# A change to a kernel

A Trainium2 kernel in raw Bass for eight cores. Each change is traced through the code before it is run; then its result is given, and at the end why.

## The inputs

From the reference program:

~~~python
kernel_name = 'mk_adj_ffn_d1_adj_r2_69e2d6'
~~~

The reference program's inputs, by name, type and shape, before any split over the cores:

~~~text
x: float32 [8, 1024, 256]
adj: int32 [8, 1024, 1024]
L0_gnn_attn_w: float32 [3, 512]
L0_gnn_attn_b: float32 [3]
L0_gnn_W1: float32 [3, 256, 1024]
L0_gnn_b1: float32 [3, 1024]
L0_gnn_W2: float32 [3, 1024, 256]
L0_gnn_b2: float32 [3, 256]
L0_gnn_g1: float32 [3, 256]
L0_gnn_beta1: float32 [3, 256]
L0_gnn_g2: float32 [3, 256]
L0_gnn_beta2: float32 [3, 256]
L0_ffn_ln_g: float32 [256]
L0_ffn_ln_b: float32 [256]
L0_ffn_attn_w: float32 [256, 256]
L0_ffn_attn_b: float32 [256]
L0_ffn_gate_w: float32 [8, 256]
L0_ffn_fc1_w: float32 [8, 1024, 256]
L0_ffn_fc1_b: float32 [8, 1024]
L0_ffn_fc2_w: float32 [8, 256, 1024]
L0_ffn_fc2_b: float32 [8, 256]
L0_ffn_next_w: float32 [256, 256]
L0_ffn_next_b: float32 [256]
~~~

## The kernel

This version passes the check below. Parts that the changes do not touch are left out, as marked.

~~~python
from contextlib import ExitStack
import concourse.bass as bass
from concourse import mybir
P = 128
F32 = mybir.dt.float32
BF16 = mybir.dt.bfloat16
F16 = mybir.dt.float16
I32 = mybir.dt.int32
ALU = mybir.AluOpType
ACT = mybir.ActivationFunctionType
CORES = 8
EPS = 1e-5
SLOPE = 0.2
NOT_NBR = 2.0 ** 100
LEAST = -(2.0 ** 120)
W_SCALE, IN_SCALE = 2.0 ** 8, 2.0 ** 4
def adj_ffn_kernel(nc, x, adj, attn_rows, attn_b, w1, w2, bias1, b2_rows, rows, norm_cols, ffn_cols, out_cols,
                   attn_w, next_w, eye, out):
    N, D = x.shape
    NT = N // P
    L = attn_rows.shape[0]
# ... lines 22 to 25 left out
    UR = 4
    U = UR * P
    HALVES = NT // UR
# ... lines 29 to 35 left out
    with ExitStack() as ctx:
        def sb(name, shape, dt=F32):
            return ctx.enter_context(nc.sbuf_tensor(name, shape, dt))
        def sem(name):
            return ctx.enter_context(nc.semaphore(name))
        X = sb("X", [P, NT, D + 1])
        nbr = sb("nbr", [P, NT, N], BF16)
# ... lines 43 to 51 left out
        row_s = sb("row_s", [P, L, 4, D])
        attn_row = sb("attn_row", [P, L, 2, D])
# ... lines 54 to 56 left out
        ident = sb("ident", [P, P])
# ... lines 58 to 63 left out
        attn_bias = sb("attn_bias", [P, L])
        k_dot = sb("k_dot", [P, L, 2])
        neg_sum = sb("neg_sum", [P, L, 2])
        s_raw = sb("s_raw", [P, NT, 2])
# ... lines 68 to 80 left out
        near_sum = sb("near_sum", [P, UR, D + 1])
        factor = sb("factor", [P, UR])
        rden = sb("rden", [P, NT])
        NORMS = 4
        stats = sb("stats", [P, NORMS, NT, 6])
        mv = sb("mv", [P, NORMS, NT, 2])
        var_e = sb("var_e", [P, NORMS, NT])
        rstd = sb("rstd", [P, NORMS, NT])
        shift = sb("shift", [P, NORMS, NT])
        neg_half = sb("neg_half", [P, NT])
        eps_row = sb("eps_row", [P, NT])
        act_tick = sb("act_tick", [P, 1])
# ... lines 93 to 98 stand in the diff
        late = prob_words[:, NT * U:2 * NT * U].rearrange("p (s d u) -> p s d u", d=KD, u=U)
# ... lines 100 to 105 stand in the diff
        agg = [ctx.enter_context(nc.psum_tensor(f"agg{i}", [P, 512], F32)) for i in range(UR)]
        ff = [ctx.enter_context(nc.psum_tensor(f"ff{i}", [P, 512], F32)) for i in range(2)]
        work = [ctx.enter_context(nc.psum_tensor(f"work{i}", [P, 512], F32)) for i in range(2)]
        s_bank = (agg[2], work[1])
        g_bank = (ff[0], work[0])
        h_bank = ff[1]
        near_g_bank, near_h_bank = work[0], agg[0]
        turn_bank = ((agg[2], agg[3]), (agg[0], agg[1]))
        sum_bank = (agg, (ff[0], ff[1], agg[0], agg[1]))
        def hid_bank(u, k):
            if u < GNN:
                return ((work[0], work[1], agg[2], agg[3]), (work[0], agg[0], agg[1], work[1]))[u % HALVES][k % HID_BANKS]
            return ((work[0], work[1], agg[2], agg[3]), (work[0], work[1], agg[0], agg[1]))[u - GNN][k % HID_BANKS]
        def nbr_bank(it):
# ... lines 120 to 126 stand in the diff
        chunk_in = [sem(f"chunk_in{i}") for i in range(W_BUFS)]
        xin_loaded = sem("xin_loaded")
        stored = sem("stored")
        ident_ready = sem("ident_ready")
        norm_consts = sem("norm_consts")
# ... lines 132 to 138 stand in the diff
        nbrt_ready = sem("nbrt_ready")
        var_ready = [sem(f"var_ready{i}") for i in range(NORMS + 1)]
        rstd_ready = [sem(f"rstd_ready{i}") for i in range(NORMS + 1)]
        shift_ready = [sem(f"shift_ready{i}") for i in range(NORMS + 1)]
        START = NORMS
        xn_ready = [sem(f"xn_ready{i}") for i in range(HALVES)]
        s_ready = sem("s_ready")
        s_done = sem("s_done")
        s_copied = sem("s_copied")
        cols_ready = sem("cols_ready")
        guard_ready = sem("guard_ready")
# ... lines 150 to 192 left out
        table_loaded = sem("table_loaded")
        dve_step = sem("dve_step")
# ... lines 195 to 201 left out
        def masks_before(u, t, by_dve):
            by = lambda v, n: sum((i in DVE_MASKS[v]) == by_dve for i in range(n))
            return sum(by(v, NT) for v in range(u)) + by(u, t + 1)
# ... lines 205 to 212 stand in the diff
                s, i = divmod(c, CHUNKS)
                if c >= W_BUFS:
                    sp.wait_ge(w_split, c - W_BUFS + 1)
                if i < W1_CHUNKS:
                    k = W_CHUNK // HID
                    src = w1[s].rearrange("(k p) n -> p k n", p=P)[:, i * k:(i + 1) * k]
                else:
# ... lines 220 to 233 stand in the diff
            for dst, src in ((bias1s[:], bias1), (norm_col[:], norm_cols), (ffn_col[:], ffn_cols), (out_col[:], out_cols),
                             (attn_row[:, 1:L], attn_rows[1:L].partition_broadcast(P)),
                             (attn_ws[:], attn_w.rearrange("(k p) n -> p k n", p=P)),
                             (next_ws[:], next_w.rearrange("(k p) n -> p k n", p=P))):
                sp.dma_start(dst, src).then_inc(consts_in, 16)
# ... lines 239 to 245 stand in the diff
                for i, (a, b) in enumerate(OUT_COLS[f]):
                    for n in range(KD):
                        sp.wait_ge(out_ready, (f + i) * KD + n + 1)
                        sp.dma_start(out[n, :, f * U + a:f * U + b], oT[:, f, n, a:b]).then_inc(stored, 16)
            sp.wait_ge(stored, (1 + HALVES) * KD * 16)
        @block.gpsimd
        def _(pool):
            steps = [0]
            def step(ins):
                steps[0] += 1
                ins.then_inc(pool_step, 1)
                pool.wait_ge(pool_step, steps[0])
            def power(kind, a, b, count):
                which = kind % NORMS
                pool.wait_ge(var_ready[kind], count)
                step(pool.tensor_tensor(var_e[:, which, a:b], mv[:, which, a:b, 1], eps_row[:, a:b], ALU.add))
                pool.tensor_tensor(rstd[:, which, a:b], var_e[:, which, a:b], neg_half[:, a:b], ALU.pow)\
                    .then_inc(rstd_ready[kind], 1)
            def own_edge(it):
                pool.wait_ge(nbr_made, it + 1)
                own = nbr[:, it, it * P:(it + 1) * P]
                pool.tensor_tensor(own, own, off_diag[:], ALU.mult).then_inc(nbr_ready, 1)
            def mask(u, t):
                l, half = divmod(u, HALVES)
# ... lines 270 to 274 left out
                pool.tensor_tensor(prob[:, 1 - half, t], prob[:, 1 - half, t], nbr_t[:, t, half * U:(half + 1) * U], ALU.subtract)\
                    .then_inc(masked, 1)
            def add_b2(u, r):
                l, half = divmod(u, HALVES)
                t = half * UR + r
                pool.wait_ge(turn_done, (u + 1) * KD)
                step(pool.tensor_tensor(h[:, t], h[:, t], row_s[:, l, 0], ALU.mult))
                pool.tensor_tensor(h[:, t], h[:, t], row_s[:, l, 1], ALU.add).then_inc(eb_ready, 1)
            def affine(u, r):
                l, half = divmod(u, HALVES)
                t = half * UR + r
                pool.wait_ge(z_ready, u * UR + r + 1)
                step(pool.tensor_tensor(X[:, t, 0:D], h[:, t], row_s[:, l, 2], ALU.mult))
                pool.tensor_tensor(X[:, t, 0:D], X[:, t, 0:D], row_s[:, l, 3] if l < L - 1 else x_in[:, t], ALU.add)\
                    .then_inc(x_ready, 1)
            pool.memset(neg_half[:], -0.5).then_inc(norm_consts, 1)
# ... lines 291 to 318 stand in the diff
                for r in range(UR):
                    power(0, r, r + 1, A * UR + r + 1)
# ... lines 321 to 331 stand in the diff
                    add_b2(B, r)
                for half in range(HALVES):
                    u, t0 = HALVES * l + half, half * UR
                    if l < L - 1 and half:
                        for do, r in ((power, 0), (mask, 0), (power, 1), (affine, 0), (power, 2), (mask, 1), (power, 3), (mask, 2),
                                      (affine, 1), (affine, 2), (mask, 3), (affine, 3)):
                            if do is power:
                                power(1, t0 + r, t0 + r + 1, u * UR + r + 1)
                            else:
                                do(u if do is affine else u + 1, r)
                    elif half == 0:
                        for r in range(UR + 1):
                            if r < UR:
                                power(1, t0 + r, t0 + r + 1, u * UR + r + 1)
# ... lines 346 to 359 left out
        def _(dve):
# ... lines 361 to 363 left out
            def step(ins):
                steps[0] += 1
                ins.then_inc(dve_step, 1)
                return steps[0]
            def need(n):
                dve.wait_ge(dve_step, n)
            def reduce(in0, in1, op0, op1, start, accum):
                junks[0] += 1
                slot = junks[0] % 2
                if junk_steps[slot]:
                    need(junk_steps[slot])
                n = in0.shape[-1]
                junk_steps[slot] = step(dve.tensor_tensor_reduce(junk[:, slot, 0:n], in0, in1, 1.0, start, op0, op1, accum))
                return junk_steps[slot]
            def ask_rstd(kind, t, src, done=True):
                which = kind % NORMS
                need(step(dve.bn_stats(stats[:, which, t], src)))
                ins = dve.bn_aggr(mv[:, which, t], stats[:, which, t])
                if done:
                    ins.then_inc(var_ready[kind], 1)
            def make_shift(kind, a, b):
# ... lines 385 to 393 stand in the diff
                step(dve.scalar_tensor_tensor(s8[:, a:b], s_ij[:, a:b, 1], 1.0 - SLOPE, zero_row[:, a:b], ALU.mult, ALU.add))
                step(dve.scalar_tensor_tensor(s2[:, a:b], s_ij[:, a:b, 1], SLOPE, zero_row[:, a:b], ALU.mult, ALU.add))
                dve.scalar_tensor_tensor(c8[:, a:b], s_ij[:, a:b, 0], attn_bias[:, l:l + 1], rise_row[:, a:b], ALU.add, ALU.mult)\
                    .then_inc(cols_ready, 1)
# ... lines 398 to 406 stand in the diff
                    need(first_max[it])
                n = reduce(s_row, nbr[:, it, half * U:(half + 1) * U], ALU.subtract, ALU.max,
                           u_half[:, 0, it:it + 1] if half else LEAST, u_half[:, half, it:it + 1])
                if not half:
                    first_max[it] = n
            first_max = [0] * NT
            LATE_ROWS = (range(UR, NT), range(UR + 2, NT), range(UR + 2, NT))
            def make_guard(a, b, um, g, h, done):
                c = c8[:, a:b]
                need(steps[0])
                step(dve.scalar_tensor_tensor(g_part[:, a:b], um, -SLOPE, c, ALU.mult, ALU.add))
                need(step(dve.scalar_tensor_tensor(h_part[:, a:b], um, -1.0, c, ALU.mult, ALU.subtract)))
                step(dve.scalar_tensor_tensor(g, um, -1.0, g_part[:, a:b], ALU.mult, ALU.min))
                dve.scalar_tensor_tensor(h, um, -SLOPE, h_part[:, a:b], ALU.mult, ALU.min).then_inc(done, 1)
            def guard(u):
                a, b = u % HALVES * UR, (u % HALVES + 1) * UR
                dve.wait_ge(cols_ready, u + 1)
                make_guard(a, b, u_half[:, 1, a:b], G[:, a:b], H[:, a:b], guard_ready)
                if u >= HALVES and u % HALVES == 0:
                    need(steps[0])
                    dve.tensor_tensor(G_drop[:], G[:, a:b], near_G[:], ALU.subtract).then_inc(drop_ready, 1)
            def guard_near(l):
                dve.wait_ge(cols_ready, l * HALVES + 1)
                make_guard(0, UR, u_half[:, 0, 0:UR], near_G[:], near_H[:], near_guard)
            def scores(u, t):
                l, half = divmod(u, HALVES)
                bank = g_bank[half]
                if l and half == 0 and t < UR:
                    bank = near_g_bank
                    if t == 0:
                        dve.wait_ge(near_bcast, l)
                        dve.wait_ge(near_h_copied, l)
                        dve.wait_ge(cols_ready, l * HALVES + 1)
                elif t == (UR if l and half == 0 else 0):
                    dve.wait_ge(bcast_done, u + 1)
                    dve.wait_ge(h_copied, u + 1)
                    dve.wait_ge(cols_ready, (l + 1) * HALVES if u else 1)
                if u == 0 and t == UR:
                    dve.wait_ge(cols_ready, HALVES)
                dve.scalar_tensor_tensor(prob[:, 1 - half, t], bank[:, 0:U], s8[:, t:t + 1], H_row[:, half], ALU.add, ALU.max)\
                    .then_inc(t_ready, 1)
                if t in DVE_MASKS[u]:
                    if u < HALVES:
                        dve.wait_ge(nbrt_ready, (half + 1) * UR)
                    dve.wait_ge(t_ready, u * NT + t + 1)
                    dve.tensor_tensor(prob[:, 1 - half, t], prob[:, 1 - half, t], nbr_t[:, t, half * U:(half + 1) * U], ALU.subtract)\
                        .then_inc(dve_masked, 1)
            def first_sums(u, rows):
                l, half = divmod(u, HALVES)
                near = l and half == 0
                done = {}
                for r in rows:
                    dve.wait_ge(agg_done, u * UR + r + 1)
                    if near:
                        dve.wait_ge(near_moved, (l - 1) * UR + r + 1)
# ... lines 462 to 469 stand in the diff
                    if near:
                        need(done[r])
                    done[r] = step(dve.reciprocal(rden[:, tile[r]:tile[r] + 1], sums[r][:, D:D + 1]))
                for r in rows:
                    need(done[r])
                    dve.scalar_tensor_tensor(h[:, tile[r]], sums[r][:, 0:D], rden[:, tile[r]:tile[r] + 1], X[:, tile[r], 0:D],
                                             ALU.mult, ALU.add).then_inc(agg_moved, 1)
                for r in rows:
                    dve.wait_ge(agg_moved, u * UR + r + 1)
                    done[r] = step(dve.bn_stats(stats[:, 0, tile[r]], h[:, tile[r]]))
                for r in rows:
                    need(done[r])
                    dve.bn_aggr(mv[:, 0, tile[r]], stats[:, 0, tile[r]]).then_inc(var_ready[0], 1)
            def first_shift(u, r):
                dve.wait_ge(rstd_ready[0], u * UR + r + 1)
                t = u % HALVES * UR + r
                make_shift(0, t, t + 1)
            def turned_low(u, d):
                l, half = divmod(u, HALVES)
                dve.wait_ge(hT_high, u * KD + d + 1)
                dve.tensor_tensor(inT[:, half, 1, d], turn_bank[half][d][:, 0:U], inT[:, half, 0, d], ALU.subtract).then_inc(hT_low, 1)
            def hidden_low(u, k):
                dve.wait_ge(hid_high, u * KH + k + 1)
                dve.tensor_tensor(hid[:, k, 1], hid_bank(u, k)[:, 0:U], hid[:, k, 0], ALU.subtract).then_inc(hid_low, 1)
            def split_low(c):
                s, i = divmod(c, CHUNKS)
                w, i = divmod(i, W1_CHUNKS)
# ... lines 497 to 499 left out
                dve.scalar_tensor_tensor(low, chunk[:, c % W_BUFS], W_SCALE, high, ALU.mult, ALU.subtract).then_inc(w_split, 1)
            def second_sum(u, r):
                l, half = divmod(u, HALVES)
# ... lines 503 to 508 left out
            def second_stats(u, r):
# ... lines 510 to 516 left out
                dve.bn_aggr(mv[:, 1, t], stats[:, 1, t]).then_inc(var_ready[1], 1)
# ... lines 518 to 521 left out
            def second_shift(u, r):
# ... lines 523 to 526 left out
                dve.wait_ge(rstd_ready[1], u * UR + r + 1)
# ... lines 528 to 531 left out
            def front_stats(f, r):
                dve.wait_ge(x_ready, (GNN - HALVES + f) * UR + r + 1)
                ask_rstd(2, f * UR + r, X[:, f * UR + r, 0:D])
            def front_first(f, r):
                t = f * UR + r
                dve.wait_ge(rstd_ready[2], t + 1)
                dve.tensor_scalar(h[:, t], X[:, t, 0:D], mv[:, 2, t, 0:1], rstd[:, 2, t:t + 1], ALU.subtract, ALU.mult)\
# ... lines 539 to 541 left out
            def front_shift(f, r):
                t = f * UR + r
                dve.wait_ge(rstd_ready[3], t + 1)
                make_shift(3, t, t + 1)
            def front_second(f, r):
                t = f * UR + r
                dve.wait_ge(rstd_ready[3], t + 1)
                dve.tensor_scalar(z2[:, t], h[:, t], mv[:, 3, t, 0:1], rstd[:, 3, t:t + 1], ALU.subtract, ALU.mult)\
                    .then_inc(front_ready, 1)
            def attention_out(f):
                for d in range(KD):
                    dve.wait_ge(attn_done, f * KD + d + 1)
                    dve.wait_ge(front_moved, f * 3 * KD + d + 1)
                    n = step(dve.scalar_tensor_tensor(xfT[:, d], work[d][:, 0:U], ffn_col[:, 2, d:d + 1], xfT[:, d],
                                                      ALU.add, ALU.add))
                    need(n)
                    need(step(dve.tensor_scalar(inT[:, f, 0, d], xfT[:, d], IN_SCALE, None, ALU.mult)))
                    dve.scalar_tensor_tensor(inT[:, f, 1, d], xfT[:, d], IN_SCALE, inT[:, f, 0, d], ALU.mult, ALU.subtract)\
                        .then_inc(xa_split, 1)
            def output(f):
                dve.wait_ge(front_moved, (f + 1) * 3 * KD)
                for i, (a, b) in enumerate(OUT_COLS[f]):
                    for n in range(KD):
                        dve.wait_ge(o_gelu, (f + i) * KD + n + 1)
# ... lines 566 to 571 stand in the diff
                    need(steps[0])
                    step(dve.tensor_tensor(attn_bias[:, 1:L], attn_bias[:, 1:L], k_dot[:, 1:L, 0], ALU.add))
                if part == 1:
                    for i in range(1, L):
                        for w in range(2):
                            step(dve.tensor_tensor(attn_row[:, i, w], attn_row[:, i, w], row_s[:, i - 1, 2], ALU.mult))
                if part == 2:
                    need(steps[0])
                    step(dve.tensor_reduce(neg_sum[:, 1:L], attn_row[:, 1:L], mybir.AxisListType.X, ALU.add))
                if part == 3:
                    need(steps[0])
                    step(dve.tensor_tensor(attn_bias[:, 1:L], attn_bias[:, 1:L], k_dot[:, 1:L, 1], ALU.add))
# ... lines 584 to 590 stand in the diff
                                                   ALU.mult, ALU.subtract)))
                dve.wait_ge(rstd_ready[START], HALVES)
                return dve.scalar_tensor_tensor(s_ij[:, a:b, w], s_mid[:, a:b, w], -1.0, rstd[:, 0, a:b], ALU.mult, ALU.mult)
# ... lines 594 to 605 stand in the diff
                ins.then_inc(var_ready[START], 1)
                if half == 0:
                    dve.wait_ge(attn_row_in, 16)
                    step(dve.tensor_reduce(neg_sum[:, 0:1], attn_row[:, 0:1], mybir.AxisListType.X, ALU.add))
                start_dots(1, half * UR, (half + 1) * UR)
# ... lines 611 to 617 stand in the diff
                chunks = iter(range(*splits(l)))
                if l == 0:
                    for it in range(0, UR, 2):
                        for half in range(HALVES):
                            row_max(l, half, it)
# ... lines 623 to 638 stand in the diff
                    for it in range(UR):
                        row_max(l, 1, it)
                    guard(A)
                    scores(A, UR - 1)
                    row_max(l, 1, UR)
                    scores(A, UR)
                    row_max(l, 1, UR + 1)
                    scores(A, UR + 1)
                    for it in late:
                        row_max(l, 0, it)
                        if it == late[0]:
                            scores(A, UR + 2)
                        row_max(l, 1, it)
                    guard(B)
                    scores(A, UR + 3)
                for t in range(NT):
                    scores(B, t)
                if l == 0:
                    dve.wait_ge(consts_in, 7 * 16)
                    dve.tensor_scalar(norm_col[:], norm_col[:], IN_SCALE, None, ALU.mult).then_inc(cols_scaled, 1)
# ... lines 659 to 756 left out
        @block.scalar
        def _(act):
            tables = [0]
# ... lines 760 to 766 stand in the diff
                act.wait_ge(shift_ready[kind], count)
                act.activation(dst, src, ACT.Identity, scale=rstd[:, which, t:t + 1], bias=shift[:, which, t:t + 1])\
# ... lines 769 to 782 stand in the diff
            def copy_h(u):
                act.wait_ge(h_bcast, u + 1)
                if u >= HALVES and u % HALVES == 0:
                    act.wait_ge(t_ready, u * NT + UR)
                act.activation(H_row[:, u % HALVES], h_bank[:, 0:U], ACT.Copy).then_inc(h_copied, 1)
            def copy_near_h(l):
                act.wait_ge(near_h_bcast, l)
                act.activation(H_row[:, 0], near_h_bank[:, 0:U], ACT.Copy).then_inc(near_h_copied, 1)
# ... lines 791 to 793 left out
            def move_near(l, r):
                act.wait_ge(near_agg_done, (l - 1) * UR + r + 1)
                act.activation(near_sum[:, r], agg[r][:, 0:D + 1], ACT.Copy).then_inc(near_moved, 1)
            def exps(u, t):
                by_dve = t in DVE_MASKS[u]
                act.wait_ge(dve_masked if by_dve else masked, masks_before(u, t, by_dve))
                act.activation(prob[:, 1 - u % HALVES, t], prob[:, 1 - u % HALVES, t], ACT.Exp, bias=s2[:, t:t + 1])\
                    .then_inc(probs_ready, 1)
            def first_norm(u, r):
                t = u % HALVES * UR + r
                normalise(0, u * UR + r + 1, h[:, t], h[:, t], t, h_ready)
            def second_norm(u, r):
                t = u % HALVES * UR + r
                normalise(1, u * UR + r + 1, h[:, t], h[:, t], t, z_ready)
            def turned(u):
                l, half = divmod(u, HALVES)
                for d in range(KD):
                    bank = turn_bank[half][d][:, 0:U]
                    act.wait_ge(turn_done, u * KD + d + 1)
                    act.activation(bank, bank, ACT.Identity, scale=norm_col[:, l, 0, d:d + 1], bias=norm_col[:, l, 1, d:d + 1])\
# ... lines 814 to 816 left out
            def gelu(u, k):
# ... lines 818 to 821 left out
                act.activation(bank, bank, ACT.Gelu, bias=bias1s[:, stage, k:k + 1],
                               scale=1.0 / (W_SCALE * IN_SCALE)).then_inc(gelu_done, 1)
            def hidden_high(u, k):
                n = u * KH + k
                act.wait_ge(gelu_done, n + 1)
                act.activation(hid[:, k, 0], hid_bank(u, k)[:, 0:U], ACT.Copy).then_inc(hid_high, 1)
# ... lines 828 to 835 left out
            def split_high(c):
                s, i = divmod(c, CHUNKS)
                w, i = divmod(i, W1_CHUNKS)
                high = (w1s, w2s)[w][:, s % W_SLOTS, 0].rearrange("p k n -> p (k n)")[:, i * W_CHUNK:(i + 1) * W_CHUNK]
                act.wait_ge(chunk_in[c % W_BUFS], (c // W_BUFS + 1) * 16)
                act.activation(high, chunk[:, c % W_BUFS], ACT.Copy, scale=W_SCALE).then_inc(w_high, 1)
            def front_second(f, r):
                t = f * UR + r
                normalise(3, t + 1, z2[:, t], h[:, t], t, front_ready)
            def front_moves(f, a, b):
                for i in range(a, b):
                    which, d = divmod(i, KD)
                    act.wait_ge(front_done, f * 3 * KD + i + 1)
                    if which == 0:
                        act.activation(xfT[:, d], agg[d][:, 0:U], ACT.Copy).then_inc(front_moved, 1)
                    elif which == 1:
                        act.activation(nT[:, d], agg[2 + d][:, 0:U], ACT.Identity, scale=ffn_col[:, 0, d:d + 1],
                                       bias=ffn_col[:, 1, d:d + 1]).then_inc(front_moved, 1)
                    else:
                        act.activation(x1T[:, f, d], agg[d][:, 0:U], ACT.Copy).then_inc(front_moved, 1)
            def expert_out(f, d, i=0):
                a, b = OUT_COLS[f][i]
                act.wait_ge(sums_done, GNN * UR + (f + i) * KD + d + 1)
                act.activation(yT[:, d, a:b], y_bank[i][d][:, 0:b - a], ACT.Identity, scale=1.0 / W_SCALE, bias=out_col[:, f, d:d + 1])\
                    .then_inc(yT_ready, 1)
            def last_gelu(f, i=0):
                a, b = OUT_COLS[f][i]
                for n in range(KD):
# ... lines 864 to 880 stand in the diff
                if l:
# ... lines 882 to 888 stand in the diff
                    exps(A, t)
                    if l and t == UR:
                        for r in range(UR):
# ... lines 892 to 903 stand in the diff
                        split_high(next(chunks))
                table(ACT.Gelu)
                for r in range(UR):
# ... lines 907 to 929 left out
                if l + 1 < L:
# ... lines 931 to 934 left out
                    copy_s(l + 1, 0)
# ... lines 936 to 971 left out
        def _(pe):
            def turn_neighbours(it):
                pe.wait_ge(nbr_ready, it + 1)
                if it == UR - 1 or it > UR:
                    pe.wait_ge(nbrt_ready, it if it > UR else 1)
                bank = nbr_bank(it)[:, :].bitcast(BF16)
                for t in range(NT):
                    ins = pe.transpose(bank[:, t * P:(t + 1) * P], nbr[:, it, t * P:(t + 1) * P], ident16[:])
                ins.then_inc(nbrt_done, 1)
            def s_rows(l, half):
                for r in range(UR):
                    t = half * UR + r
                    pe.wait_ge(s_ready, l * NT + t + 1)
                    ins = pe.transpose(s_bank[half][:, r * P:(r + 1) * P], s_ij[:, t, 1:2].to_broadcast([P, P]), ident[:])
                ins.then_inc(s_done, 1)
            def broadcast(u):
                half = u % HALVES
                pe.wait_ge(guard_ready, u + 1)
# ... lines 990 to 993 left out
                for bank, col, done in ((h_bank, H, h_bcast), (g_bank[half], G, bcast_done)):
                    for r in range(UR):
                        t = half * UR + r
                        ins = pe.transpose(bank[:, r * P:(r + 1) * P], col[:, t:t + 1].to_broadcast([P, P]), ident[:])
                    ins.then_inc(done, 1)
            def broadcast_near(l):
# ... lines 1000 to 1002 left out
                for bank, col, done in ((near_h_bank, near_H, near_h_bcast), (near_g_bank, near_G, near_bcast)):
                    for r in range(UR):
                        ins = pe.transpose(bank[:, r * P:(r + 1) * P], col[:, r:r + 1].to_broadcast([P, P]), ident[:])
                    ins.then_inc(done, 1)
            def aggregate(u, r, t):
                l, half = divmod(u, HALVES)
                if r == 0:
                    pe.wait_ge(probs_ready, u * NT + t + 1)
                    if l == 0:
                        pe.wait_ge(xn_ready[t // UR], t % UR + 1)
                        pe.wait_ge(ones_set, 1)
                    else:
# ... lines 1015 to 1021 stand in the diff
                    pe.wait_ge(hT_low, u * KD)
                if t == 0 and half and r >= 2:
                    pe.wait_ge(agg_moved, (u - 1) * UR + r - 1)
                ins = pe.matmul(sum_bank[half][r][:, 0:D + 1], prob[:, 1 - half, t, r * P:(r + 1) * P], X[:, t, :],
                                start=(t == 0 or bool(near) and t == UR),
                                stop=(t == NT - 1 or bool(near) and t == UR - 1))
                if near and t == UR - 1:
                    ins.then_inc(near_agg_done, 1)
                if t == NT - 1:
                    ins.then_inc(agg_done, 1)
            def turn(u):
                half = u % HALVES
                pe.wait_ge(agg_moved, (u + 1) * UR)
                for d in range(KD):
                    for r in range(UR):
# ... lines 1037 to 1039 left out
                        ins = pe.transpose(turn_bank[half][d][:, r * P:(r + 1) * P], h[:, t, d * P:(d + 1) * P], ident[:])
                    ins.then_inc(turn_done, 1)
            PARTS = ((0, 0), (1, 0), (0, 1))
            def hidden(u, k):
# ... lines 1044 to 1054 left out
                for i, j in PARTS:
                    for d in range(KD):
                        if k == 0 and u < GNN:
                            pe.wait_ge(hT_low if j else hT_high, u * KD + d + 1)
                        ins = pe.matmul(hid_bank(u, k)[:, 0:U], w1s[:, slot, i, d, k * P:(k + 1) * P], inT[:, half, j, d],
                                        start=(d == 0 and i + j == 0), stop=(d == KD - 1 and j == 1))
                ins.then_inc(hid_done, 1)
            FIRST_TWO = ((0, 0, KH - 2), (1, 0, KH - 4), (0, KH - 2, KH), (1, KH - 4, KH))
            def sums(u, r, a=0, b=KH):
                l, half = divmod(u, HALVES)
# ... lines 1065 to 1072 left out
                for k in range(a, b):
                    if r < 2:
                        pe.wait_ge(hid_low, u * KH + k + 1)
                    for i, j in PARTS:
                        ins = pe.matmul(ff[r % 2][:, 0:D], hid[:, k, i, r * P:(r + 1) * P],
                                        w2s[:, slot, j, k], start=(k == 0 and i + j == 0), stop=(k == KH - 1 and j == 1))
                if b == KH:
                    ins.then_inc(sums_done, 1)
            def front_turn(f, a, b):
                pe.wait_ge(front_ready, (f + 1) * UR)
                for i in range(a, b):
                    which, d = divmod(i, KD)
                    if which == 2:
                        pe.wait_ge(front_moved, f * 3 * KD + d + 1)
# ... lines 1087 to 1093 stand in the diff
                for d in range(KD):
                    for c in range(KD):
                        pe.wait_ge(front_moved, f * 3 * KD + KD + c + 1)
                        ins = pe.matmul(work[d][:, 0:U], attn_ws[:, c, d * P:(d + 1) * P], nT[:, c], start=(c == 0), stop=(c == KD - 1))
                    ins.then_inc(attn_done, 1)
            def expert_sums(f, d, i=0, first=0, last=KH):
# ... lines 1100 to 1110 left out
                for k in range(first, last):
                    if i == 0:
                        pe.wait_ge(hid_low, u * KH + k + 1)
                    for j, i_hid in PARTS:
                        ins = pe.matmul(y_bank[i][d][:, 0:b - a], w2s[:, slot, j, k, d * P:(d + 1) * P], hid[:, k, i_hid, a:b],
                                        start=(k == 0 and i_hid + j == 0), stop=(k == KH - 1 and i_hid == 1))
                if last == KH:
                    ins.then_inc(sums_done, 1)
            def last_product(f, i=0):
                a, b = OUT_COLS[f][i]
                for c in range(KD):
                    pe.wait_ge(yT_ready, (f + i) * KD + c + 1)
                    for n in range(KD):
                        if f and c == 0 and i == 0:
                            pe.wait_ge(o_gelu, n + 1)
                        ins = pe.matmul(next_bank[i][n][:, 0:b - a], next_ws[:, c, n * P:(n + 1) * P], yT[:, c, a:b],
# ... lines 1127 to 1133 stand in the diff
            for it in range(UR):
                turn_neighbours(it)
            for l in range(L):
                A, B = HALVES * l, HALVES * l + 1
                if l == 0:
                    broadcast(A)
                    turn_neighbours(UR)
                    turn_neighbours(UR + 1)
                for t in range(NT):
                    for r in range(UR):
                        aggregate(A, r, t)
                    if l and t == 0:
# ... lines 1146 to 1154 stand in the diff
                        for r in pair:
                            aggregate(B, r, t)
                        if pair[0] and t == NT - 4:
# ... lines 1158 to 1198 left out
def kernel(**inputs):
# ... lines 1200 to 1203 left out
    B, N, D = a["x"].shape
    E = a["L0_ffn_fc1_w"].shape[0]
    L = a["L0_gnn_W1"].shape[0]
    HALVES = 2
# ... lines 1208 to 1241 left out
~~~

## The check

Each version is built for the chip and then run in the instruction-level simulator with its race detector on. The run must end, and the outputs must be finite and agree with the reference within bounds. A version can fail by a data race, a semaphore race, a deadlock, NaN or inf, wrong values, a read of memory that it has not written, or a refusal by the build. The simulator fills memory that was never written with NaN and refuses most reads of bytes that still belong to an earlier tile. The race detector takes semaphore waits and drains, with what follows from them, as order. Queue order serves between TensorE's matmuls and transposes, except in the row-tile case below; on another engine it does not order a compute instruction's write after an earlier compute instruction's read, whatever the distance. It also counts as data races, when nothing orders them, two engines on one PSUM bank and 32-partition quadrant, reads included; two matmuls from different row tiles of one tiling mode into one bank and quadrant; and two Pool instructions in which different Q7 cores both read or both write the same 16 partitions, the cores being counted from each operand's start partition. A wait on an engine's compute instruction covers its earlier compute instructions. Most reads of SBUF or PSUM bytes last written under another tensor's name are refused, padding included.

## Change 1, to the kernel above

~~~diff
--- before.py
+++ after.py
@@ -93,6 +93,7 @@
         zero_row = sb("zero_row", [P, NT])
         rise_row = sb("rise_row", [P, NT])
         far_col = sb("far_col", [P, 1])
+        tick_in = sb("tick_in", [P, 1])
         prob_words = prob[:, :, :, :].rearrange("p a t u -> p (a t u)")
         adj_in = prob_words.bitcast(I32).rearrange("p (t n) -> p t n", t=NT)
         hid = prob_words[:, 0:KH * U].bitcast(F16).rearrange("p (k i u) -> p k i u", k=KH, i=2)
@@ -100,6 +101,8 @@
         xfT, nT, x1T = late[:, 0], late[:, 1], late[:, 2:4]
         nbr_words = nbr[:, :, :].rearrange("p t n -> p (t n)").bitcast(F32).rearrange("p (s t d) -> p s t d", s=2, d=D)
         H_row = hT_rest
+        x_raw = h
+        b2_rows_in = near_sum[:, 0:L, 0:D]
         x_in, z2 = nbr_words[:, 0], nbr_words[:, 1]
         nbr_t_words = nbr_t[:, :, :].rearrange("p t n -> p (t n)").bitcast(F32).rearrange("p (s d u) -> p s d u", d=KD, u=U)
         oT, yT = nbr_t_words[:, 0:2], nbr_t_words[:, 2]
@@ -120,7 +123,8 @@
             return (agg[0], agg[1], agg[3], agg[0])[it] if it < UR else work[0]
         x_loaded = [sem(f"x_loaded{i}") for i in range(HALVES)]
         adj_loaded = [sem(f"adj_loaded{i}") for i in range(NT)]
-        attn_in = sem("attn_in")
+        ident_in = sem("ident_in")
+        bias_in = sem("bias_in")
         attn_row_in = sem("attn_row_in")
         rows_in = sem("rows_in")
         consts_in = sem("consts_in")
@@ -132,7 +136,6 @@
         ones_set = sem("ones_set")
         far_set = sem("far_set")
         cols_scaled = sem("cols_scaled")
-        b2_added = sem("b2_added")
         nbr_made = sem("nbr_made")
         nbr_ready = sem("nbr_ready")
         nbrt_done = sem("nbrt_done")
@@ -205,8 +208,8 @@
         OUT_COLS = (((0, U),), ((0, U // 2), (U // 2, U)))
         y_bank = (ff, work)
         next_bank = ((agg[2], agg[3]), (agg[0], agg[1]))
-        def rows_of(tensor, t0, n):
-            return tensor[t0 * P:(t0 + n) * P, :].rearrange("(t p) d -> p t d", p=P)
+        def half_rows(tensor, half):
+            return tensor[half * U:(half + 1) * U, :].rearrange("(p q) d -> p q d", q=UR)
         @block.sync
         def _(sp):
             def load_chunk(c):
@@ -220,14 +223,13 @@
                     k = W_CHUNK // D
                     src = w2[s].rearrange("(k p) n -> p k n", p=P)[:, (i - W1_CHUNKS) * k:(i - W1_CHUNKS + 1) * k]
                 sp.dma_start(chunk[:, c % W_BUFS].rearrange("p (k n) -> p k n", k=k), src).then_inc(chunk_in[c % W_BUFS], 16)
-            sp.dma_start(X[:, 0:UR, 0:D], rows_of(x, 0, UR)).then_inc(x_loaded[0], 16)
+            sp.dma_start(x_raw[:, 0:UR], half_rows(x, 0)).then_inc(x_loaded[0], 16)
             sp.dma_start(attn_row[:, 0:1], attn_rows[0:1].partition_broadcast(P)).then_inc(attn_row_in, 16)
-            sp.dma_start(X[:, UR:NT, 0:D], rows_of(x, UR, UR)).then_inc(x_loaded[1], 16)
-            sp.dma_start(ident[:], eye).then_inc(attn_in, 16)
-            sp.dma_start(attn_bias[:], attn_b.partition_broadcast(P)).then_inc(attn_in, 16)
+            sp.dma_start(x_raw[:, UR:NT], half_rows(x, 1)).then_inc(x_loaded[1], 16)
             for t in range(NT):
-                sp.dma_start(adj_in[:, (t + UR) % NT], adj[t * P:(t + 1) * P, :]).then_inc(adj_loaded[t], 16)
-            for dst, src in ((h[:, 0:L], b2_rows.partition_broadcast(P)), (row_s[:], rows.partition_broadcast(P))):
+                half, q = divmod(t, UR)
+                sp.dma_start(adj_in[:, (t + UR) % NT], half_rows(adj, half)[:, q]).then_inc(adj_loaded[t], 16)
+            for dst, src in ((b2_rows_in, b2_rows.partition_broadcast(P)), (row_s[:], rows.partition_broadcast(P))):
                 sp.dma_start(dst, src).then_inc(rows_in, 16)
             for c in range(CHUNKS):
                 load_chunk(c)
@@ -239,7 +241,8 @@
             for c in range(CHUNKS, (STAGES - 1) * CHUNKS):
                 load_chunk(c)
             sp.wait_ge(guard_ready, GNN)
-            sp.dma_start(x_in, rows_of(x, 0, NT)).then_inc(xin_loaded, 16)
+            for half in range(HALVES):
+                sp.dma_start(x_in[:, half * UR:(half + 1) * UR], half_rows(x, half)).then_inc(xin_loaded, 16)
             for c in range((STAGES - 1) * CHUNKS, STAGES * CHUNKS):
                 load_chunk(c)
             for f in range(HALVES):
@@ -291,28 +294,23 @@
             pool.memset(eps_row[:], EPS).then_inc(norm_consts, 1)
             pool.wait_ge(norm_consts, 2)
             power(START, 0, UR, 1)
-            pool.wait_ge(attn_in, 2 * 16)
+            pool.wait_ge(ident_in, 16)
             pool.tensor_copy(ident16[:], ident[:]).then_inc(ident_ready, 1)
             step(pool.tensor_scalar(off_diag[:], ident[:], -1.0, 1.0, ALU.mult, ALU.add))
             power(START, UR, NT, 2)
             for it in range(UR):
                 own_edge(it)
-            pool.wait_ge(cols_ready, 1)
-            for t in range(UR):
-                pool.tensor_scalar(X[:, t, 0:D], X[:, t, 0:D], mv[:, 0, t, 0:1], rstd[:, 0, t:t + 1], ALU.subtract, ALU.mult)\
-                    .then_inc(xn_ready[0], 1)
-            for it in range(UR, UR + 2):
-                own_edge(it)
-            pool.wait_ge(rows_in, 2 * 16)
-            for i in range(L):
-                ins = pool.tensor_tensor(row_s[:, i, 1], row_s[:, i, 1], h[:, i], ALU.add)
-            ins.then_inc(b2_added, 1)
-            own_edge(UR + 2)
+            pool.wait_ge(rstd_ready[START], HALVES)
+            for t in range(NT):
+                pool.tensor_scalar(X[:, t, 0:D], x_raw[:, t], mv[:, 0, t, 0:1], rstd[:, 0, t:t + 1], ALU.subtract, ALU.mult)\
+                    .then_inc(xn_ready[t // UR], 1)
+                if t in (UR - 1, UR + 2, NT - 1):
+                    own_edge((UR, UR + 1, UR + 2)[(UR - 1, UR + 2, NT - 1).index(t)])
             for l in range(L):
                 A, B = HALVES * l, HALVES * l + 1
                 for t in range(UR if l else 0, NT):
                     mask(A, t)
-                    if l == 0 and t == 1:
+                    if l == 0 and t == 2:
                         own_edge(UR + 3)
                 for t in range(NT):
                     mask(B, t)
@@ -321,11 +319,13 @@
                 for r in range(UR):
                     power(0, UR + r, UR + r + 1, B * UR + r + 1)
                     if l == L - 1 and r % 2:
-                        pool.wait_ge(xin_loaded, 16)
+                        pool.wait_ge(xin_loaded, HALVES * 16)
                         for t in range(UR + 2) if r == 1 else range(UR + 2, NT):
                             step(pool.tensor_tensor(x_in[:, t], x_in[:, t], row_s[:, l, 3], ALU.add))
                 if l == 0:
-                    pool.wait_ge(b2_added, 1)
+                    pool.wait_ge(rows_in, 2 * 16)
+                    for i in range(L):
+                        step(pool.tensor_tensor(row_s[:, i, 1], row_s[:, i, 1], b2_rows_in[:, i], ALU.add))
                 for r in range(UR):
                     add_b2(A, r)
                 for r in range(UR):
@@ -385,9 +385,6 @@
                 which = kind % NORMS
                 dve.scalar_tensor_tensor(shift[:, which, a:b], mv[:, which, a:b, 0], -1.0, rstd[:, which, a:b], ALU.mult, ALU.mult)\
                     .then_inc(shift_ready[kind], 1)
-            def normalise(t):
-                dve.tensor_scalar(X[:, t, 0:D], X[:, t, 0:D], mv[:, 0, t, 0:1], rstd[:, 0, t:t + 1], ALU.subtract, ALU.mult)\
-                    .then_inc(xn_ready[1], 1)
             def columns(l, half):
                 a, b = half * UR, (half + 1) * UR
                 dve.wait_ge(s_ready, l * NT + b)
@@ -398,9 +395,9 @@
             def row_max(l, half, it):
                 if l == 0:
                     dve.wait_ge(nbr_ready, it + 1)
-                copied = it in LATE_ROWS[l] and (l == 0 or half == 0)
+                copied = it in LATE_ROWS[l] and half == 0
                 if copied:
-                    dve.wait_ge(s_copied, l + HALVES if l else half + 1)
+                    dve.wait_ge(s_copied, l + 1)
                 dve.wait_ge(s_done, l * HALVES + half + 1)
                 s_row = first_s[:, half] if copied else s_bank[half][:, 0:U]
                 if half:
@@ -462,8 +459,6 @@
                         dve.wait_ge(factor_ready, l)
                         done[r] = step(dve.scalar_tensor_tensor(near_sum[:, r], near_sum[:, r], factor[:, r:r + 1],
                                                                 sum_bank[half][r][:, 0:D + 1], ALU.mult, ALU.add))
-                if u == 0:
-                    dve.wait_ge(b2_added, 1)
                 sums = [near_sum[:, r] if near else sum_bank[half][r] for r in range(UR)]
                 tile = [half * UR + r for r in range(UR)]
                 for r in rows:
@@ -566,6 +561,7 @@
                         dve.tensor_tensor(oT[:, f, n, a:b], oT[:, f, n, a:b], x1T[:, f, n, a:b], ALU.add).then_inc(out_ready, 1)
             def score_rows(part):
                 if part == 0:
+                    dve.wait_ge(rows_in, 2 * 16)
                     for i in range(1, L):
                         for w in range(2):
                             reduce(row_s[:, i - 1, 3], attn_row[:, i, w], ALU.mult, ALU.add, 0.0, k_dot[:, i, w:w + 1])
@@ -584,7 +580,7 @@
                     need(step(dve.tensor_scalar(neg_sum[:, 1:L], neg_sum[:, 1:L], -1.0, None, ALU.mult)))
             def start_dots(w, a, b):
                 for t in range(a, b):
-                    reduce(X[:, t, 0:D], attn_row[:, 0, w], ALU.mult, ALU.add, 0.0, s_raw[:, t, w:w + 1])
+                    reduce(x_raw[:, t], attn_row[:, 0, w], ALU.mult, ALU.add, 0.0, s_raw[:, t, w:w + 1])
             def start_scores(w, a, b):
                 need(steps[0])
                 need(step(dve.scalar_tensor_tensor(s_mid[:, a:b, w], mv[:, 0, a:b, 0], neg_sum[:, 0, w:w + 1], s_raw[:, a:b, w],
@@ -594,12 +590,13 @@
             dve.memset(X[:, :, D:D + 1], 1.0).then_inc(ones_set, 1)
             step(dve.memset(zero_row[:], 0.0))
             step(dve.memset(rise_row[:], 1.0 - SLOPE))
+            dve.memset(tick_in[:], 0.0).then_inc(far_set, 1)
             dve.memset(far_col[:], NOT_NBR).then_inc(far_set, 1)
             for half in range(HALVES):
                 tiles = range(half * UR, (half + 1) * UR)
                 dve.wait_ge(x_loaded[half], 16)
                 for t in tiles:
-                    step(dve.bn_stats(stats[:, 0, t], X[:, t, 0:D]))
+                    step(dve.bn_stats(stats[:, 0, t], x_raw[:, t]))
                 need(steps[0])
                 for t in tiles:
                     ins = dve.bn_aggr(mv[:, 0, t], stats[:, 0, t])
@@ -611,7 +608,7 @@
             start_scores(1, 0, NT).then_inc(s_ready, NT)
             start_dots(0, 0, UR)
             need(step(start_scores(0, 0, UR)))
-            dve.wait_ge(attn_in, 2 * 16)
+            dve.wait_ge(bias_in, 16)
             columns(0, 0)
             for l in range(L):
                 A, B = HALVES * l, HALVES * l + 1
@@ -623,16 +620,16 @@
                             row_max(l, half, it + 1)
                     guard(A)
                     start_dots(0, UR, NT)
-                    scores(A, 0)
                     need(step(start_scores(0, UR, NT)))
                     columns(0, 1)
-                    for t in range(1, NT):
+                    scores(A, 0)
+                    scores(A, 1)
+                    for t in range(2, NT):
                         scores(A, t)
-                        if t <= UR:
-                            normalise(UR + t - 1)
-                            for it in (UR + (t - 1) // 2 * 2, UR + (t - 1) // 2 * 2 + 1):
-                                row_max(l, (t - 1) % 2, it)
-                        if t == UR:
+                        if t < UR + 2:
+                            for half in range(HALVES):
+                                row_max(l, half, UR + t - 2)
+                        if t == UR + 1:
                             guard(B)
                 else:
                     late = LATE_ROWS[l]
@@ -760,7 +757,7 @@
             def table(function):
                 if tables[0]:
                     act.wait_ge(table_loaded, tables[0])
-                act.activation(act_tick[:], ident[:, 0:1], function).then_inc(table_loaded, 1)
+                act.activation(act_tick[:], tick_in[:], function).then_inc(table_loaded, 1)
                 tables[0] += 1
             def normalise(kind, count, dst, src, t, done):
                 which = kind % NORMS
@@ -769,14 +766,16 @@
                     .then_inc(done, 1)
             def neighbours(it):
                 act.wait_ge(adj_loaded[it], 16)
-                act.activation(nbr[:, it], adj_in[:, (it + UR) % NT], ACT.Relu, scale=-NOT_NBR, bias=far_col[:, 0:1]).then_inc(nbr_made, 1)
+                src = adj_in[:, (it + UR) % NT].rearrange("p (h x q) -> p h q x", h=HALVES, q=UR)
+                dst = nbr[:, it].rearrange("p (h q x) -> p h q x", h=HALVES, q=UR)
+                act.activation(dst, src, ACT.Relu, scale=-NOT_NBR, bias=far_col[:, 0:1]).then_inc(nbr_made, 1)
             def neighbours_turned(it):
                 act.wait_ge(nbrt_done, it + 1)
                 src = nbr_bank(it)[:, :].bitcast(BF16).rearrange("p (t n) -> p t n", n=P)
                 act.activation(nbr_t[:, :, it * P:(it + 1) * P], src, ACT.Copy).then_inc(nbrt_ready, 1)
             def copy_s(l, half):
                 if l == 0:
-                    act.wait_ge(guard_ready, 1)
+                    act.wait_ge(s_done, half + 1)
                 else:
                     act.wait_ge(ff_moved, (l * HALVES - 1) * UR + 1)
                 act.activation(first_s[:, half], s_bank[half][:, 0:U], ACT.Copy).then_inc(s_copied, 1)
@@ -864,17 +863,17 @@
                     act.wait_ge(next_done, (f + i) * KD + n + 1)
                     act.activation(oT[:, f, n, a:b], next_bank[i][n][:, 0:b - a], ACT.Gelu, bias=out_col[:, HALVES, n:n + 1])\
                         .then_inc(o_gelu, 1)
-            act.wait_ge(attn_in, 2 * 16)
+            act.dma_start(ident[:], eye).then_inc(ident_in, 16)
+            act.dma_start(attn_bias[:], attn_b.partition_broadcast(P)).then_inc(bias_in, 16)
+            act.wait_ge(far_set, 2)
             table(ACT.Exp)
-            act.wait_ge(far_set, 1)
             for it in range(UR):
                 neighbours(it)
+            copy_s(0, 0)
             for it in range(UR):
                 neighbours_turned(it)
             for it in range(2):
                 neighbours(UR + it)
-            for half in range(HALVES):
-                copy_s(0, half)
             for l in range(L):
                 A, B = HALVES * l, HALVES * l + 1
                 chunks = iter(range(*splits(l)))
@@ -882,7 +881,7 @@
                     make_factor(l)
                 copy_h(A)
                 if l == 0:
-                    neighbours_turned(UR)
+                    neighbours(UR + 2)
                 else:
                     exps(A, UR - 1)
                 for t in range(UR if l else 0, NT):
@@ -892,12 +891,12 @@
                             move_near(l, r)
                     if l and UR < t:
                         split_high(next(chunks))
-                    if t == (UR, NT - 2, NT - 2)[l]:
+                    if t == (NT - 2, NT - 2, NT - 2)[l]:
                         copy_h(B)
-                    if l == 0 and t < 2:
-                        neighbours(UR + 2 + t)
-                    if l == 0 and t < UR - 1:
-                        neighbours_turned(UR + 1 + t)
+                    if l == 0 and t == 1:
+                        neighbours(UR + 3)
+                    if l == 0 and t < UR:
+                        neighbours_turned(UR + t)
                 for t in range(NT):
                     exps(B, t)
                     if l == 0 and t % 2:
@@ -1015,7 +1014,7 @@
                         pe.wait_ge(x_ready, (l - 1) * NT + t + 1)
                 near = l and half == 0
                 if half == t == 0 and agg[r] is s_bank[0]:
-                    pe.wait_ge(s_copied, l + HALVES if l else 1)
+                    pe.wait_ge(s_copied, l + 1)
                 if near and t == UR:
                     pe.wait_ge(near_moved, (l - 1) * UR + r + 1)
                 if t == 0 and half == 0 and l:
@@ -1087,7 +1086,8 @@
                     for r in range(UR):
                         t = f * UR + r
                         src = (h[:, t], z2[:, t], X[:, t, 0:D])[which]
-                        ins = pe.transpose(agg[d + 2 * (which == 1)][:, r * P:(r + 1) * P], src[:, d * P:(d + 1) * P], ident[:])
+                        dst = agg[d + 2 * (which == 1)][:, 0:U].rearrange("p (x q) -> p q x", q=UR)[:, r]
+                        ins = pe.transpose(dst, src[:, d * P:(d + 1) * P], ident[:])
                     ins.then_inc(front_done, 1)
             def attention(f):
                 pe.wait_ge(hid_low, (GNN + f) * KH)
@@ -1127,7 +1127,7 @@
                                         start=(c == 0), stop=(c == KD - 1))
                         if c == KD - 1:
                             ins.then_inc(next_done, 1)
-            pe.wait_ge(attn_in, 2 * 16)
+            pe.wait_ge(ident_in, 16)
             for half in range(HALVES):
                 s_rows(0, half)
             pe.wait_ge(ident_ready, 1)
@@ -1146,9 +1146,9 @@
                         s_rows(l, 1)
                     if l and t == 2:
                         broadcast(A)
-                    if l == 0 and t < 2:
-                        turn_neighbours(UR + 2 + t)
-                    if t == (UR - 1, NT - 3, NT - 3)[l]:
+                    if l == 0 and t in (1, 2):
+                        turn_neighbours(UR + 1 + t)
+                    if t == (NT - 3, NT - 3, NT - 3)[l]:
                         broadcast(B)
                 for pair in ((0, 1), (2, 3)):
                     for t in range(NT):
~~~

### Trace

1. The hunks in order.
 - New SBUF tile `tick_in`.
 - Aliases: `x_raw = h`, and `b2_rows_in` over `near_sum[:, 0:L, 0:D]`.
 - Semaphores: `attn_in` splits into `ident_in` and `bias_in`; `b2_added` goes.
 - `half_rows` replaces `rows_of`, so a tile holds nodes `half*U + p*UR + q`.
 - SP loads x into `h`, adj with the new row order, b2 rows into `near_sum`, and `x_in` by two DMAs.
 - Pool normalises all 8 tiles from `x_raw` into `X`, moves the own edges, and adds b2 late.
 - DVE loses `normalise`; `row_max` copies only for half 0; `start_dots` and `bn_stats` read `x_raw`; the scores/row_max interleave changes.
 - ACT takes two DMAs, the table tick reads `tick_in`, `neighbours` permutes columns, and `copy_s(0, 0)` moves up with a new wait. `neighbours` and `neighbours_turned` shift.
 - PE: `s_copied` counts, strided outputs in `front_turn`, new places for `turn_neighbours` and `broadcast(B)`.

2. Node order. Tile t = half*4+q, partition p holds node half*512 + 4p + q. For adj columns, source `(h x q)` reads column h*512 + 4x + q and the destination `(h q x)` puts it at h*512 + 128q + x. Column h=1, q=2, x=5 is node 534 and lands at 773. Tile 6, partition 5 is also node 512+20+2 = 534, and 6*128+5 = 773. The diagonal slice in `own_edge`, `nbr[:, it, it*P:(it+1)*P]`, stays the diagonal. In `front_turn`, tile r goes to columns 4x+r, which restores node order inside half f. The output is 4-byte fp32, so the paired-slot rule for 1- and 2-byte transposes in the Trainium skill's PSUM page does not apply. `x_in` uses the same order, so the residual matches. The values agree.

3. `h` as raw input. Who overwrites it early? The first printed later writer is `first_sums(0, …)` after `agg_done`. That follows aggregates over all t, which waited `xn_ready[t // UR], t % UR + 1`, hence Pool's reads of all eight tiles. DVE's own `reduce` reads carry `dve_step`, and `start_scores` begins with `need(steps[0])`. Closed by `need(step(start_scores(0, UR, NT)))` and the `agg_done` wait.

4. `mv` and `rstd` on Pool: `power(START, UR, NT, 2)` waits `var_ready[START]` at 2, so every `bn_aggr` of both halves is covered, and with it the x DMAs that DVE waited for. `pool.wait_ge(rstd_ready[START], HALVES)` covers Pool's own pow writes. Pool operands all start at partition 0, so cores own equal partitions.

5. `near_sum` as b2 staging: two DMAs give `rows_in` 32, and Pool waits 32 before its adds, each a waited `step`. ACT's `move_near(1, r)` needs `near_agg_done`, which needs `x_ready` from Pool's affine, later in Pool's stepped order. DVE's `score_rows(0)` reads `row_s` slot 3 while Pool writes slot 1; the waits match. `xin_loaded` reaches 32 and is awaited at 32.

6. `adj_in` aliases `prob`. Slot (it+4)%8 has 1024 words. `scores(A, t)` writes words 4096+512t, slots 4 to 7, holding it 0 to 3; the first row maxima waited for `nbr_ready` 4. `scores(B, t)` writes slots 0 to 3, holding it 4 to 7. Those are awaited by `row_max(l, half, UR + t - 2)` for t = 2..5, it = 4..7, before `guard(B)`. Closed.

7. Deadlock at l = 0? PE runs broadcast(A), turn 4, then turn 5, which waits `nbrt_ready` 5. ACT supplies that at t=0 after `exps(A, 0)`. This needs `scores(A, 0)` with its mask; Pool's mask(A,1), for the next exp, follows `own_edge(6)`, needing `nbr_made` 7. `neighbours(UR + 2)` comes right after `copy_h(A)`, before the exp. `scores(A, 0)` needs broadcast(A), issued before turn 5. At t=1 ACT does exps(A,1), then neighbours(7), then neighbours_turned(5); PE turn 6 waits `nbrt_ready` 6. Pool's `own_edge(7)` follows mask 2 and waits `nbr_made` 8. PE turn 7 at t=2 waits `nbr_ready` 8 and `nbrt_ready` 7, given by neighbours_turned(6) at ACT's t=2. DVE's row_max(…, 7) at t=5 then passes and guard(B) releases broadcast(B), issued at t=5. No cycle appears; the wait lines inside `broadcast` are left out.

8. `tick_in` is written by a memset with `far_set` 1, `far_col` with 2; `act.wait_ge(far_set, 2)` stands before the table tick. `ident` is loaded from ACT and awaited by Pool and PE on `ident_in` 16.

9. `s_bank[1]` = work[1]. `row_max(0, 1, 4..7)` now reads it directly. The new l=0 turns use work[0] and `g_bank[1]` is work[0]. work[1] is first rewritten by hidden(0,1), after `hT_low` from DVE, which comes after those row maxima. Closed.

10. `s_bank[0]` = agg[2]. The early copy is `act.wait_ge(s_done, half + 1)` and then `act.activation(first_s[:, half], s_bank[half][:, 0:U], ACT.Copy)`, with half 0, issued after neighbours(0..3). The old wait was `guard_ready` 1, which DVE raises only after row_max for it 0..3. DVE's `row_max(0, 0, it)` for it 0..3 has `copied` False, since `LATE_ROWS[0]` is range(4, 8), so `s_row = s_bank[half][:, 0:U]`: a DVE read of agg[2], all partitions.
 Does anything order the two reads? In the direction DVE before ACT: before the copy, ACT waits for `far_set`, its table tick, `adj_loaded[0..3]` and `s_done` 1. None comes from a DVE row maximum; `far_set` comes from DVE's opening memsets. In the direction ACT before DVE: row_max(0,0,0) waits `nbr_ready` 1 and `s_done` 1. `nbr_ready` 1 descends from neighbours(0), and even `nbr_ready` 4 descends only from neighbours(3), which precedes the copy. `s_copied` is awaited only when `copied` is True.
 So for it = 0..3 nothing relates DVE's read of agg[2] to ACT's.

11. Does read against read matter? The Trainium skill's page on PSUM says ScalarE-read with VectorE-read on one bank and quadrant raises `PSUM_COLLISION`, with colliding readers mostly getting wrong data. The check counts it as a data race, reads included. The 512-column copy and the row reduce both span all quadrants. Semaphore order is missing whatever the timing.

12. The changed `s_copied` counts are consistent: copy_s(0,0) gives 1, copy_s(1,0) gives 2, awaited as `l + 1`. The write to agg[2] by aggregate(0,2,0) waits for the copy, and follows DVE's early reads through the guard.

13. Weighing: the permutation, aliasing and progress hold as far as printed. The fault is ACT's `copy_s(0, 0)` against DVE's `row_max(0, 0, 0..3)` on agg[2], unordered in both directions since the `guard_ready` wait was removed. It lies near the start of the kernel, ahead of any output. The forecast is a data race in the form of a PSUM bank conflict.

Verdict before the run: it fails with a data race (chance of passing: 4 in 100).

### Result

The version failed with a data race.

~~~text
PsumBankConflict: PSUM bank conflict (core 0): DVE READ(agg2) and the earlier Activation READ(agg2) both use PSUM bank 2, partitions 0-31, and nothing orders them: the earlier instruction is Activation instruction #8 and engine DVE is only synchronized with Activation instructions through #4.
Prior Instruction I-2161 : ACT Activation wait:S[s_done]>=1 out=[dt.float32@first_s_set:[[1024, 128], [1, 512]]] in=[dt.float32@agg2_set:[[512, 128], [1, 512]], 0, 1, 0] func=ActivationFunctionType.Copy  update:S[s_copied]++1
Current Instruction I-801 : DVE TENSOR_TENSOR_REDUCE_SUB_MAX wait:S[dve_step]>=23 out=[dt.bfloat16@junk_set+512:[[1024, 128], [1, 512]], dt.float32@u_half_set:[[16, 128], [1, 1]]] in=[dt.float32@agg2_set:[[512, 128], [1, 512]], dt.bfloat16@nbr_set:[[8192, 128], [1, 512]], -1329227995784916000000000000000000000, 1] isa_opcode=174 verify=True op_name=TENSOR_TENSOR_REDUCE_SUB_MAX rd1_en=True subdim=0 shape=CustomDveShape.TTSS imm2=0.0 row=2 perf_max=0 stateful=False 
~~~

## Trying a fix

Step 10 found this. The message's Activation read is `copy_s(0, 0)`, waiting only for `s_done` 1. The DVE read is an early `row_max(0, 0, it)` on agg2, for which `copied` is False. Layer 0, half 0 must read `first_s` throughout, keeping the early copy.

~~~diff
--- before.py
+++ after.py
@@ -396,5 +396,5 @@
                 if l == 0:
                     dve.wait_ge(nbr_ready, it + 1)
-                copied = it in LATE_ROWS[l] and half == 0
+                copied = half == 0 and (l == 0 or it in LATE_ROWS[l])
                 if copied:
                     dve.wait_ge(s_copied, l + 1)
~~~

All eight layer 0, half 0 row maxima now wait for `s_copied` 1 and read SBUF, so DVE leaves agg2 to ACT. The copy needs `s_done`, the adjacency loads and `far_set`, none of which needs a row maximum, so no cycle appears. Later layers keep their choice and count. The remaining risk is a second fault in the moved turns and broadcasts, whose waits are partly left out; the printed order there looks sound. Chance of passing: 85 in 100.

The patched version passed the check.

The run confirms that the simulator's check passes; the patched version was not run on a chip. The patch cures the fault and keeps the early copy. It gives up the first row maxima starting before that copy. "Layer 0, half 0 must read `first_s` throughout" is too strong: for `it` 0 to 3, reads of `s_bank[0]` made after a wait for `s_copied` would be ordered against the copy too, and an ACT wait for `guard_ready` before the copy would order the direct reads ahead of it.

## Why change 1 failed

The check and the Trainium skill's PSUM page give the deciding rule: two engines on one bank and quadrant collide, reads included. Before the change, `act.wait_ge(guard_ready, 1)` put the copy after DVE's direct reads, and the later half-0 maxima read `first_s` after `s_copied`. A chip would be harmed when the reads overlap, with an error and mostly wrong data (not run).

The trace in hindsight. The forecast before the first run was right. Step 10 decided it by testing the order both ways, and step 11 supplied the rule of read against read. One detail of step 10 is false: ACT does not wait for its table tick before the copy, because `if tables[0]:` skips that wait at the first `table` call. The conclusion does not depend on it. Step 7 rested partly on left-out wait lines in `broadcast`, and on the left-out start of `mask`. The patched version passed with the node permutation, the `h` and `near_sum` aliases, the new turn and broadcast places and the early copy unchanged. That settles, in the simulator, the doubts of steps 2 to 9 and the `s_copied` counts of step 12. Step 7's schedule differs there only in that DVE's first row maxima also wait for the copy.

To carry over. When a PSUM read is moved earlier by swapping its wait for the producer's semaphore, check that some semaphore still orders it against every other engine's access, read or write, to the same bank and quadrant, in one direction or the other.
